# A change to a kernel

A Trainium2 kernel in raw Bass for eight cores. Each change is traced through the code before it is run; then its result is given, and at the end why.

## The inputs

From the reference program:

~~~python
kernel_name = 'mk_seq_postln_d1_jaxref_2048_7a1d29'
def setup_inputs(seed: int = 0):
    np.random.seed(seed)
    _w = jnp.asarray
    def _L0_attn_setup():
        import jax, jax.numpy as jnp
        import numpy as np
        B, T, D = (4, 2048, 2048)
        HS, NH, NG = (128, 16, 4)
        R = NH // NG
        key = jax.random.key(seed)
        ks = jax.random.split(key, 8)
        s = 0.02
        return {'x': jax.random.normal(ks[0], (B, T, D), dtype=jnp.float32), 'WQ': jax.random.normal(ks[1], (HS * NH, D), dtype=jnp.float32) * s, 'bQ': jax.random.normal(ks[2], (HS * NH,), dtype=jnp.float32) * s, 'WK': jax.random.normal(ks[3], (HS * NG, D), dtype=jnp.float32) * s, 'bK': jax.random.normal(ks[4], (HS * NG,), dtype=jnp.float32) * s, 'WV': jax.random.normal(ks[5], (HS * NG, D), dtype=jnp.float32) * s, 'bV': jax.random.normal(ks[6], (HS * NG,), dtype=jnp.float32) * s, 'proj': jax.random.normal(ks[7], (HS * NH, D), dtype=jnp.float32) * s}
    _L0_attn_in = _L0_attn_setup()
    def _L0_ffn_setup():
        import jax, jax.numpy as jnp
        import numpy as np
        B, S, H, I = (1, 64, 2048, 6144)
        def _quantized_matmul(x, w, scale):
            wq = w.astype(jnp.float8_e4m3fn).astype(x.dtype)
            y = jnp.einsum('bsi,io->bso', x, wq)
            return y * scale
        key = jax.random.key(seed)
        ks = jax.random.split(key, 7)
        return {'x': jax.random.normal(ks[0], (B, S, H), dtype=jnp.float32), 'gate_w': jax.random.normal(ks[1], (H, I), dtype=jnp.float32) * 0.02, 'up_w': jax.random.normal(ks[2], (H, I), dtype=jnp.float32) * 0.02, 'down_w': jax.random.normal(ks[3], (I, H), dtype=jnp.float32) * 0.02, 'gate_scale': jax.random.uniform(ks[4], (I,), dtype=jnp.float32, minval=0.5, maxval=1.5), 'up_scale': jax.random.uniform(ks[5], (I,), dtype=jnp.float32, minval=0.5, maxval=1.5), 'down_scale': jax.random.uniform(ks[6], (H,), dtype=jnp.float32, minval=0.5, maxval=1.5)}
    _L0_ffn_in = _L0_ffn_setup()
    _d = {
        "L0_attn_x": _L0_attn_in["x"],
        "L0_attn_WQ": _L0_attn_in["WQ"],
        "L0_attn_bQ": _L0_attn_in["bQ"],
        "L0_attn_WK": _L0_attn_in["WK"],
        "L0_attn_bK": _L0_attn_in["bK"],
        "L0_attn_WV": _L0_attn_in["WV"],
        "L0_attn_bV": _L0_attn_in["bV"],
        "L0_attn_proj": _L0_attn_in["proj"],
        "L0_ffn_gate_w": _L0_ffn_in["gate_w"],
        "L0_ffn_up_w": _L0_ffn_in["up_w"],
        "L0_ffn_down_w": _L0_ffn_in["down_w"],
        "L0_ffn_gate_scale": _L0_ffn_in["gate_scale"],
        "L0_ffn_up_scale": _L0_ffn_in["up_scale"],
        "L0_ffn_down_scale": _L0_ffn_in["down_scale"],
    }
    _x0 = _d["L0_attn_x"]
    _d["L0_attn_x"] = jax.random.normal(jax.random.fold_in(jax.random.key(seed), 1), (4, 2048, 2048), dtype=_x0.dtype)
    del _x0
    return _d
~~~

## The kernel

This version passes the check below. Parts that the changes do not touch are left out, as marked.

~~~python
import contextlib
import itertools
import numpy as np
import ml_dtypes
import concourse.bass as bass
import concourse.mybir as mybir
from concourse.bass_utils import run_bass_kernel_spmd
from concourse.alu_op_type import AluOpType
AF = mybir.ActivationFunctionType
AX = mybir.AxisListType
F32 = mybir.dt.float32
BF16 = mybir.dt.bfloat16
I32 = mybir.dt.int32
ADD, SUB, MUL, MAXOP = AluOpType.add, AluOpType.subtract, AluOpType.mult, AluOpType.max
BAND, BOR = AluOpType.bitwise_and, AluOpType.bitwise_or
INV_SQRT_HS = 0.08838834764831845
B, T, D, I = 4, 2048, 2048, 6144
DC, IC, NQ, NTOK = D // 128, I // 128, 8, 1024
NCORES = 2 * B
CHUNKS = [[0, 3, 4, 7, 8, 11, 12, 15], [1, 2, 5, 6, 9, 10, 13, 14]]
EXT = [256 * (q + 1) for q in range(NQ)]
EXPBITS, HALFBIT = 0x7F800000, 0x00400000
SHIFT = float(2 ** 20)
MAGIC_MIN = 1.5 * 2.0 ** 14
PIECES = [(k, i, p) for i in range(2) for k in "gu" for p in range(2)]
NP_EARLY = len(PIECES)
STEP_P = []
# ... lines 28 to 34 left out
NPC = len(PIECES)
assert NPC == 288
ND_AT = [sum(1 for x in PIECES[:j + 1] if x[0] == "d") for j in range(NPC)]
PIECE = {x: j for j, x in enumerate(PIECES)}
NF0 = 42
SPILL = {x: j for j, x in enumerate((i, h) for i in range(IC) for h in range(2) if h or i >= NF0)}
NX = 96
KV_FIRST = {0: 0, 1: 16, 2: 64, 3: 80}
Q_FIRST = {0: 32, 1: 48}
SQN, XFN, WRN = 6, 4, 4
def phase_of(n):
    for sc, f in KV_FIRST.items():
        if f <= n < f + DC:
            return ("kv", sc, n - f)
    for h, f in Q_FIRST.items():
        if f <= n < f + DC:
            return ("q", h, n - f)
PHASES = [(0, "kv", 0, 0), (16, "kv", 1, 8), (32, "q", 0, 16), (48, "q", 1, 20), (64, "kv", 2, 24), (80, "kv", 3, 32)]
EVICT_AFTER = {f + DC - 1 + 5: (f, kind, k, e0) for f, kind, k, e0 in PHASES if f + DC - 1 + 5 < NX}
EVICT_END = PHASES[-1]
WQ_AT = {12 + (5 * w) // 4: w for w in range(DC)}
RND_A1 = {41: 1, 44: 1, 47: 1, 50: 1, 55: 1, 58: 1, 61: 1, 64: 1}
assert sum(RND_A1.values()) == NP_EARLY
NG = [(EXT[q] + 511) // 512 for q in range(NQ)]
GW = [[min(512, EXT[q] - 512 * g) for g in range(NG[q])] for q in range(NQ)]
G0 = [sum(NG[:q]) for q in range(NQ + 1)]
SCOL = [0, 512, 1024] + [0] * (NQ - 3)
GROUPS = [(q, g) for q in range(NQ) for g in range(NG[q])]
PROJ_AT = [0, 0, 2, 2, 0, 0, 0, 0]
SCORE_AT = [3, 4, 5, 6, 7, None, None, None]
def last_group(n):
    q, g = GROUPS[n]
    return g == NG[q] - 1
def gu_at(i, h):
    return 1 + (i + 2 * h if i < 2 else 2 * i + h)
def build_program():
    nc = bass.Bass("TRN2", target_bir_lowering=False)
    dram = lambda n, s, d, k="ExternalInput": nc.dram_tensor(n, s, d, kind=k).ap()
    x_seq_t = dram("x_seq_t", [D, T], F32)
    x_own_t = dram("x_own_t", [D, NTOK], F32)
    x_own = dram("x_own", [NQ, 128, D], F32)
    wqt = dram("wqt", [D, D], F32)
    wkt = dram("wkt", [D, 512], F32)
# ... lines 78 to 89 left out
    eyeb = dram("eyeb", [128, 128], BF16)
    y = dram("y", [NQ, 128, D], F32, k="ExternalOutput")
    sc_d = dram("sc_d", [48, 128, 2048], BF16, k="Internal")
    sc_x1 = dram("sc_x1", [NQ, 128, D], F32, k="Internal")
    sc_f = dram("sc_f", [2, IC, 128, 1024], BF16, k="Internal")
    es = contextlib.ExitStack()
    BASE = 16512
    def at(n, kb, s, d):
        return nc.alloc_sbuf_tensor_at(n, s, d, offset=BASE + int(kb * 1024))
    def sem(n):
        return es.enter_context(nc.semaphore(n))
    BVI = at("BVI", 0, [128, 512], F32)
    QW = [at(f"QW{p}", 2 + 4 * p, [128, 1024], F32) for p in range(4)]
    QM = [at(f"QM{p}", 18 + 4 * p, [128, 1024], F32) for p in range(2)]
    WG = [at(f"WG{p}", 26 + 8 * p, [128, 2048], BF16) for p in range(2)]
    WU = [at(f"WU{p}", 30 + 8 * p, [128, 2048], BF16) for p in range(2)]
    KH = [at(f"KH{s}", 42 + 16 * s, [128, 2048], BF16) for s in range(4)]
    KL = [at(f"KL{s}", 46 + 16 * s, [128, 2048], BF16) for s in range(4)]
    VH = [at(f"VH{s}", 50 + 16 * s, [128, 2048], BF16) for s in range(4)]
    VL = [at(f"VL{s}", 54 + 16 * s, [128, 2048], BF16) for s in range(4)]
    WKR = [at(f"WKR{i}", 58 + 4 * i, [128, 512], F32) for i in range(WRN)]
    WVR = [at(f"WVR{i}", 60 + 4 * i, [128, 512], F32) for i in range(WRN)]
    WQH = at("WQH", 74, [128, DC * 512], BF16)
    WQL = at("WQL", 90, [128, DC * 512], BF16)
    WQX = [at("WQXa", 106, [128, 2048], F32), at("WQXb", 2, [128, 2048], F32)]
    WQT = at("WQT", 114, [128, 1024], F32)
    WQR = [at(f"WQR{i}", 118 + 2 * i, [128, 512], F32) for i in range(2)]
    QZ = at("QZ", 106, [128, 8 * 2 * 4 * 128], BF16)
    WKH = at("WKH", 122, [128, DC * 512], BF16)
    WKL = at("WKL", 138, [128, DC * 512], BF16)
    WVH = at("WVH", 154, [128, DC * 512], BF16)
    WVL = at("WVL", 170, [128, DC * 512], BF16)
    SQH = [at(f"SQH{i}", 186 + 2 * i, [128, 512], BF16) for i in range(SQN)]
    SQL = [at(f"SQL{i}", 187 + 2 * i, [128, 512], BF16) for i in range(SQN)]
    XF = [at(f"XF{i}", 198 + 2 * i, [128, 512], F32) for i in range(XFN)]
    PSH = at("PSH", 122, [128, 4 * D], BF16)
    PSL = at("PSL", 138, [128, 4 * D], BF16)
# ... lines 127 to 130 left out
    ZHL = at("ZHL", 180, [128, 1024], BF16)
    ZH, ZL = ZHL[:, 0:512], ZHL[:, 512:1024]
    PT = [at(f"PT{i}", 182 + 2 * i, [128, 1024], BF16) for i in range(3)]
    MSK = [at(f"MSK{i}", 188 + i, [128, 512], BF16) for i in range(2)]
    PRJ = [at(f"PRJ{i}", (2, 10, 18, 198)[i], [128, D], F32) for i in range(4)]
    R = [at(f"R{i}", 154 + 8 * i, [128, D], F32) for i in range(2)]
    XNH = [at(f"XNH{i}", 170 + 8 * i, [128, D], BF16) for i in range(2)]
    XNL = [at(f"XNL{i}", 174 + 8 * i, [128, D], BF16) for i in range(2)]
    XO = [at(f"XO{i}", (2, 10, 18, 198, 190, 82, 90, 98)[i], [128, D], F32) for i in range(NQ)]
    XT = [at(f"XT{i}", 42 + 32 * i, [128, 4, 2, DC, 128], BF16) for i in range(2)]
    ZERO = nc.alloc_sbuf_tensor_at("ZERO", [128, 512], BF16, offset=BASE + 196 * 1024)
    GS = [at(f"GS{i}", 190 + 2 * i, [128, 512], F32) for i in range(2)]
    FF = [at(f"FF{i}", 194 + 2 * i, [128, 512], F32) for i in range(2)]
    FO = [at(f"FO{i}", 198 + 2 * i, [128, 1024], BF16) for i in range(2)]
    DO = [at(f"DO{i}", 202 + 2 * i, [128, 1024], BF16) for i in range(2)]
    F0 = [at(f"F0_{i}", 106 + 2 * i, [128, 1024], BF16) for i in range(NF0)]
    WD = [at(f"WD{i}", 2 + 4 * i, [128, 2048], BF16) for i in range(6)]
    DSC = at("DSC", 26, [128, D], F32)
    Y = [at(f"Y{i}", 42 + 8 * i, [128, D], F32) for i in range(4)]
    F0T = at("F0T", 106 + 2 * NF0, [128, 1024 * (IC - NF0)], BF16)
    F1 = [at(f"F1_{g}", (74 if g < 4 else 106) + 8 * g, [128, 4096], BF16) for g in range(12)]
    WDL = WD[0:2] + [at(f"WDL{i}", 106 + 4 * i, [128, 2048], BF16) for i in range(8)] + \
        [at(f"WDL{i}", 34 + 4 * (i - 8), [128, 2048], BF16) for i in range(8, 10)]
    TD = [at(f"TD{i}", 202 + 2 * i, [128, 512], F32) for i in range(2)]
    small = [BASE + 206 * 1024]
    def sm(n, cols, d=F32):
        t = nc.alloc_sbuf_tensor_at(n, [128, cols], d, offset=small[0])
        small[0] += -(-cols * (2 if d == BF16 else 4) // 32) * 32
        assert small[0] <= 229344
        return t
    IDB = sm("IDB", 128, BF16)
    GSC, USC = sm("GSC", IC), sm("USC", IC)
    BQR, BQ8, BQS, BK = sm("BQR", 16), sm("BQ8", 8), sm("BQS", 4), sm("BK", 4)
    NEGM = [sm(f"NEGM{i}", 1) for i in range(2)]
    RS = [sm(f"RS{i}", 4) for i in range(2)]
    RSUM = sm("RSUM", 1)
    RR = [sm(f"RR{i}", 1) for i in range(4)]
    STATS = sm("STATS", 96)
    MV, VE, SD, R0, T1, RSTD, NMR = [sm(n, 8) for n in ("MV", "VE", "SD", "R0", "T1", "RSTD", "NMR")]
    with contextlib.ExitStack() as st:
        PSA = st.enter_context(nc.psum_tensor("PSA", [128, 2048], F32))
        PSB = st.enter_context(nc.psum_tensor("PSB", [128, 2048], F32))
    with contextlib.ExitStack() as st:
        st.enter_context(nc.psum_tensor("PSA_again", [128, 2048], F32))
        TB = [st.enter_context(nc.psum_tensor(f"TB{i}", [128, 1024], BF16)) for i in range(4)]
# ... lines 176 to 193 left out
    s_psh, s_psl = sem("proj_hi"), sem("proj_lo")
    s_xo = [sem(f"xo_in{p}") for p in range(NQ)]
    s_pm, s_ra, s_var, s_sd, s_rstd = sem("out_matmul"), sem("out_added"), sem("var_ready"), sem("std_ready"), sem("rstd_ready")
    s_nh, s_n1, s_nl = sem("xn_hi"), sem("xn_done"), sem("xn_lo")
    s_th = [sem(f"xn_hi_turned{p}") for p in range(2)]
    s_tl = [sem(f"xn_lo_turned{p}") for p in range(2)]
    s_x1o = [sem(f"x1_out{p}") for p in range(2)]
    s_fo = [sem(f"f_out{p}") for p in range(2)]
# ... lines 202 to 210 left out
    def bank_done(e, f, kind, k, b):
        nb = 8 if kind == "kv" else 4
        if b == nb - 1:
            e.wait_ge(s_xd, f + DC)
        else:
            before = sum((7 if p[1] == "kv" else 3) for p in PHASES if p[0] < f)
            e.wait_ge(s_bk7, before + b + 1)
    def qz(q, hl, gg):
        o = ((q * 2 + hl) * 4 + gg) * 128
        return QZ[:, o:o + 128]
    def q_half(h, hl, oc):
        v = QZ[:].rearrange("p (q l g c) -> p q l g c", q=8, l=2, g=4)
        return v[:, 4 * h:4 * h + 4, hl, oc, :]
    def sy(e):
# ... lines 225 to 234 left out
            if n >= XFN:
                e.wait_ge(s_xl, n - XFN + 1)
            src = x_seq_t if kind == "kv" else x_own_t
            e.dma_start(out=XF[n % XFN][:], in_=src[d * 128:(d + 1) * 128, k * 512:(k + 1) * 512]
                        ).then_inc(s_xf[n % XFN], 16)
        e.wait_ge(s_xd, NX - 4)
        for i in range(2):
            e.dma_start(out=MSK[i][:], in_=masks[i]).then_inc(s_msk, 16)
        for q in range(NQ):
            z_turn(e, q)
            if q == 1:
                xo_load(e, 0, s_psl, 1)
                xo_load(e, 1, s_psl, 2)
            if q == 2:
                xo_load(e, 2, s_psl, 3)
                xo_load(e, 3, s_psl, 4)
            if q == 6:
                xo_load(e, 4, s_t, len(GROUPS))
                for t in range(5, NQ):
                    xo_load(e, t, s_pv, len(GROUPS))
        for t in range(NQ):
            e.wait_ge(s_nh, t + 1)
            e.dma_start(out=XT[t // 4][:, t % 4, 0], in_=XNH[t % 2][:], transpose=True).then_inc(s_th[t % 2], 16)
            e.wait_ge(s_n1, t + 1)
            if t < 7:
                e.dma_start(out=sc_x1[t], in_=R[t % 2][:]).then_inc(s_x1o[t % 2], 16)
            e.wait_ge(s_nl, t + 1)
            e.dma_start(out=XT[t // 4][:, t % 4, 1], in_=XNL[t % 2][:], transpose=True).then_inc(s_tl[t % 2], 16)
        e.dma_start(out=sc_x1[7], in_=R[1][:]).then_inc(s_x1o[1], 16)
        for (i, h), m in SPILL.items():
            e.wait_ge(s_fl, 2 * i + h + 1)
            e.dma_start(out=sc_f[h, i], in_=FO[m % 2][:]).then_inc(s_fo[m % 2], 16)
            if i == 46 and h == 1:
                e.wait_ge(s_qd, NPC)
                e.wait_ge(s_st[0], 16 * 48)
                e.wait_ge(s_st[1], 16 * 48)
                for dk in range(6):
                    e.dma_start(out=WD[dk][:], in_=sc_d[dk]).then_inc(s_wd[dk], 16)
                e.wait_ge(s_um, 2 * 47)
                e.dma_start(out=DSC[:], in_=dscb).then_inc(s_ds, 16)
        for m in range(2):
            e.wait_ge(s_fo[m], 16 * (len(SPILL) // 2))
        e.dma_start(out=F0T[:].rearrange("p (i c) -> p i c", c=1024),
                    in_=sc_f[0, NF0:IC].rearrange("i p c -> p i c")).then_inc(s_f0, 16)
        for dk in range(6, 86):
            h, c, g = dk // 48, dk // 12 % 4, dk % 12
            e.wait_ge(s_dt, dk - 5)
            e.dma_start(out=WD[dk % 6][:], in_=sc_d[dk % 48]).then_inc(s_wd[dk % 6], 16)
            if c == 0 and g == 6:
                if h:
                    e.wait_ge(s_yo, 64)
                for t in range(4):
                    e.dma_start(out=Y[t][:], in_=sc_x1[4 * h + t]).then_inc(s_yl, 16)
            if dk in (14, 18, 22, 26):
                f1_load(e, (dk - 14) // 4)
            if 36 + 4 + 6 <= dk < 54:
                f1_load(e, dk - 42)
            if dk == 53:
                y_out(e, 0)
            if dk >= 64 and dk < 74:
                e.dma_start(out=WDL[dk - 62][:], in_=sc_d[dk - 26]).then_inc(s_wl3, 16)
        y_out(e, 1)
        e.wait_ge(s_yo, 16 * 11)
    def z_turn(e, q):
        e.wait_ge(s_zl, q + 1)
        e.dma_start(out=QZ[:, q * 1024:(q + 1) * 1024].rearrange("p (j c) -> p j c", c=128), in_=ZHL[:],
                    transpose=True).then_inc(s_zd, 16)
    def xo_load(e, t, free, n):
        e.wait_ge(free, n)
        e.dma_start(out=XO[t][:], in_=x_own[t]).then_inc(s_xo[t], 16)
    def f1_load(e, g):
        e.dma_start(out=F1[g][:].rearrange("p (i c) -> p i c", c=1024),
                    in_=sc_f[1, 4 * g:4 * g + 4].rearrange("i p c -> p i c")).then_inc(s_f1[g], 16)
    def y_out(e, h):
        for t in range(4):
            if h and t == 3:
                for c in (2, 3):
                    sl = slice(c * 512, (c + 1) * 512)
                    e.wait_ge(s_yv, c - 1)
                    e.dma_start(out=y[7][:, sl], in_=Y[3][:, sl]).then_inc(s_yo, 16)
            else:
                e.wait_ge(s_yn, 4 * h + t + 1)
                e.dma_start(out=y[4 * h + t], in_=Y[t][:]).then_inc(s_yo, 16)
    def gp(e):
        e.dma_start(out=WVR[0][:], in_=wvt[0:128, :]).then_inc(s_wv0, 16)
        for w in range(DC):
            if w < 2:
                e.wait_ge(s_xl, 9 + w)
            else:
                e.wait_ge(s_wqa, w - 1)
            e.dma_start(out=WQX[w % 2][:], in_=wqt[w * 128:(w + 1) * 128, :]).then_inc(s_wq[w % 2], 16)
        def load(j):
            k, i, p = PIECES[j]
            src = {"g": wgate, "u": wup, "d": wdown}[k]
            e.dma_start(out=QW[j % 4][:], in_=src[i][:, p * 1024:(p + 1) * 1024]).then_inc(s_qw[j % 4], 16)
        e.wait_ge(s_wqa, DC)
        for j in range(4):
            load(j)
        for j in range(NP_EARLY):
            e.wait_ge(s_qd, j + 1)
            if j + 4 < NP_EARLY:
                load(j + 4)
        for group in ((0, 1, 2), (3,)):
            for r, gg in itertools.product(range(4), group):
                src = proj[(gg + 4 * r) * 128:(gg + 4 * r + 1) * 128, :]
                if r == 0:
                    if gg == 3:
                        e.wait_ge(s_xl, NX)
                    e.dma_start(out=PRJ[gg][:], in_=src).then_inc(s_pj[gg], 16)
                else:
                    e.wait_ge(s_pj[gg], 16 * r)
                    e.dma_start(out=PRJ[gg][:], in_=src, accum_op=ADD).then_inc(s_pj[gg], 16)
        e.wait_ge(s_ra, 12)
        for j in range(NP_EARLY, NP_EARLY + 4):
            load(j)
        for j in range(NP_EARLY, NPC):
            k, i, p = PIECES[j]
            e.wait_ge(s_qd, j + 1)
            if k == "d":
                m = ND_AT[j] - 1
                e.dma_start(out=sc_d[i][:, p * 1024:(p + 1) * 1024], in_=DO[m % 2][:]).then_inc(s_st[m % 2], 16)
            if j + 4 < NPC:
                load(j + 4)
    def ac(e):
        nv = [0]
        def shift(n, last):
            for j in range(nv[0], min(nv[0] + n, last)):
                e.wait_ge(s_qw[j % 4], 16 * (j // 4 + 1))
                if j >= 2:
                    e.wait_ge(s_qd, j - 1)
                e.activation(QM[j % 2][:], QW[j % 4][:], AF.Copy, bias=0.0, scale=SHIFT).then_inc(s_qv, 1)
            nv[0] = min(nv[0] + n, last)
        e.dma_start(out=XF[0][:], in_=x_seq_t[0:128, 0:512]).then_inc(s_xf[0], 16)
        e.wait_ge(s_zero, 1)
        e.activation(SD[:, 0:1], R0[:, 0:1], AF.Copy)
        def evict_hi(f, kind, k, e0):
            if kind == "kv":
                for b in range(8):
                    bank_done(e, f, kind, k, b)
                    if b < 4:
                        e.activation(KH[k][:, b * 512:(b + 1) * 512], bank[b], AF.Identity,
                                     bias=BK[:, b:b + 1], scale=1.0).then_inc(s_eh, 1)
                    else:
                        e.activation(VH[k][:, (b - 4) * 512:(b - 3) * 512], bank[b], AF.Copy).then_inc(s_eh, 1)
            else:
                if k == 0:
                    e.wait_ge(s_bqs, 1)
                for oc in range(4):
                    bank_done(e, f, kind, k, oc)
                    e.activation(q_half(k, 0, oc), bank[4 * k + oc].rearrange("p (a b) -> p a b", b=128),
                                 AF.Identity, bias=BQS[:, oc:oc + 1], scale=1.0).then_inc(s_eh, 1)
        for n in range(NX):
            if n < DC and n:
                e.wait_ge(s_wr[n % WRN], 32 * (n // WRN + 1) - (16 if n % WRN == 0 else 0))
                e.activation(WKH[:, n * 512:(n + 1) * 512], WKR[n % WRN][:], AF.Copy)
                e.activation(WVH[:, n * 512:(n + 1) * 512], WVR[n % WRN][:], AF.Copy).then_inc(s_wh, 1)
            e.wait_ge(s_xf[n % XFN], 16 * (n // XFN + 1))
            if n >= SQN:
                e.wait_ge(s_xd, n - SQN + 1)
            if n == 5:
                e.wait_ge(s_warm, 1)
            e.activation(SQH[n % SQN][:], XF[n % XFN][:], AF.Copy).then_inc(s_xh, 1)
            if n == 0:
                e.wait_ge(s_wv0, 16)
                e.activation(WVH[:, 0:512], WVR[0][:], AF.Copy).then_inc(s_wh, 1)
            if n == 3:
                for dst, src in ((BQR, bq), (BK, bk), (IDB, eyeb), (GSC, gsc), (USC, usc), (BVI, bvb)):
                    e.dma_start(out=dst[:], in_=src).then_inc(s_const, 16)
            if n - 1 in WQ_AT:
                w = WQ_AT[n - 1]
                e.wait_ge(s_wqr, w + 1)
                e.activation(WQH[:, w * 512:(w + 1) * 512], WQR[w % 2][:], AF.Copy).then_inc(s_wqh, 1)
            if n in EVICT_AFTER:
                e.wait_ge(s_const, 96)
                evict_hi(*EVICT_AFTER[n])
            if n == 38:
                shift(1, NP_EARLY)
            if n in RND_A1:
                shift(1, NP_EARLY)
        evict_hi(*EVICT_END)
        def expo(q, g):
            if g == 0:
                e.wait_ge(s_mx, q + 1)
                if q >= 2:
                    e.wait_ge(s_ph, G0[q - 1])
                    e.wait_ge(s_rr, q - 1)
            w = GW[q][g]
            o = SCOL[q] + g * 512
            e.activation(P32[q % 2][:, g * 512:g * 512 + w], PSA[:, o:o + w], AF.Exp, bias=NEGM[q % 2][:],
                         scale=1.0, accum_out=RS[q % 2][:, g:g + 1]).then_inc(s_ex, 1)
        def pt_copy(q, g):
            n, w = G0[q] + g, GW[q][g]
            e.wait_ge(s_t, n + 1)
            if n >= 3:
                e.wait_ge(s_pv, n - 2)
            e.activation(PT[n % 3][:, 0:2 * w], TB[n % 2][:, 0:2 * w], AF.Copy).then_inc(s_ev, 1)
        expo(0, 0)
        expo(1, 0)
        pt_copy(0, 0)
        expo(2, 0)
        expo(2, 1)
        pt_copy(1, 0)
        for q in range(NQ):
            x = SCORE_AT[q]
            for g in range(NG[q]):
                n = G0[q] + g
                if n + 2 < len(GROUPS):
                    pt_copy(*GROUPS[n + 2])
                if g == 0:
                    for gg in range(sum(PROJ_AT[:q]), sum(PROJ_AT[:q + 1])):
                        e.wait_ge(s_pj[gg], 64)
                        e.activation(PSH[:, gg * D:(gg + 1) * D], PRJ[gg][:], AF.Copy).then_inc(s_psh, 1)
                if x:
                    for k in range(NG[x]) if last_group(n) else ():
                        if k >= min(g, NG[x]):
                            expo(x, k)
                    if not last_group(n) and g < NG[x]:
                        expo(x, g)
            e.wait_ge(s_z, q + 1)
# ... lines 454 to 456 left out
        def norm(t):
            rs, nm = RSTD[:, t % 2:t % 2 + 1], NMR[:, t % 2:t % 2 + 1]
            e.wait_ge(s_rstd, t + 1)
            if t == 1:
                e.wait_ge(s_zd, 16 * NQ)
            if t >= 2:
                e.wait_ge(s_th[t % 2], 16 * (t // 2))
            e.activation(XNH[t % 2][:], R[t % 2][:], AF.Identity, bias=nm, scale=rs).then_inc(s_nh, 1)
            e.activation(R[t % 2][:], R[t % 2][:], AF.Identity, bias=nm, scale=rs).then_inc(s_n1, 1)
        for t in range(NQ):
            e.wait_ge(s_var, t + 1)
            e.activation(SD[:, t % 2:t % 2 + 1], VE[:, t % 2:t % 2 + 1], AF.Sqrt).then_inc(s_sd, 1)
            norm(t)
        def silu(k):
            i, h = k // 2, k % 2
            e.wait_ge(s_gm, gu_at(i, h))
            if k >= 2:
                e.wait_ge(s_f, k - 1)
            e.activation(GS[h][:], bank[4 * (i % 2) + h], AF.Silu, scale=GSC[:, i:i + 1]).then_inc(s_gs, 1)
        def f_hi(k):
            i, h = k // 2, k % 2
            e.wait_ge(s_f, k + 1)
            m = SPILL.get((i, h))
            if m is not None and m >= 2:
                e.wait_ge(s_fo[m % 2], 16 * (m // 2))
            if k == 48:
                e.wait_ge(s_x1o[0], 64)
                e.wait_ge(s_x1o[1], 64)
            e.activation(f_slot(i, h)[:, 0:512], FF[h][:], AF.Copy).then_inc(s_fh, 1)
# ... lines 486 to 510 left out
    def f_slot(i, h):
        m = SPILL.get((i, h))
        return F0[i] if m is None else FO[m % 2]
    def dv(e):
        nr = [0]
        def rnd(n):
            for j in range(nr[0], nr[0] + n):
# ... lines 518 to 531 left out
                e.drain()
                e.scalar_tensor_tensor(w[:], m[:], MAGIC_MIN, w[:], MAXOP, SUB)
                e.drain()
                e.scalar_tensor_tensor(out, m[:], MAGIC_MIN, w[:], MAXOP, SUB).then_inc(s_qd, 1)
            nr[0] += n
        def evict_lo(f, kind, k, e0):
            if kind == "kv":
                for b in range(8):
                    e.wait_ge(s_eh, e0 + b + 1)
                    if b < 4:
                        e.scalar_tensor_tensor(KL[k][:, b * 512:(b + 1) * 512], bank[b], BK[:, b:b + 1],
                                               KH[k][:, b * 512:(b + 1) * 512], ADD, SUB).then_inc(s_el, 1)
                    else:
                        o = (b - 4) * 512
                        e.tensor_tensor(VL[k][:, o:o + 512], bank[b], VH[k][:, o:o + 512], SUB).then_inc(s_el, 1)
            else:
                for oc in range(4):
                    e.wait_ge(s_eh, e0 + oc + 1)
                    e.scalar_tensor_tensor(q_half(k, 1, oc), bank[4 * k + oc].rearrange("p (a b) -> p a b", b=128),
                                           BQS[:, oc:oc + 1], q_half(k, 0, oc), ADD, SUB).then_inc(s_el, 1)
        def wq_lo(w):
            e.wait_ge(s_wqh, w + 1)
            e.tensor_tensor(WQL[:, w * 512:(w + 1) * 512], WQR[w % 2][:], WQH[:, w * 512:(w + 1) * 512], SUB
                            ).then_inc(s_wql, 1)
        e.memset(R0[:], 0.0)
        e.memset(ZERO[:], 0.0).then_inc(s_zero, 1)
        for n in range(NX):
            if n == 0:
                e.wait_ge(s_wr[0], 16)
                e.tensor_copy(WKH[:, 0:512], WKR[0][:])
                e.drain()
                e.tensor_tensor(WKL[:, 0:512], WKR[0][:], WKH[:, 0:512], SUB).then_inc(s_wk0, 1)
                e.wait_ge(s_xh, 1)
                e.tensor_tensor(SQL[0][:], XF[0][:], SQH[0][:], SUB).then_inc(s_xl, 1)
                e.wait_ge(s_wh, 1)
                e.tensor_tensor(WVL[:, 0:512], WVR[0][:], WVH[:, 0:512], SUB).then_inc(s_wl, 1)
                continue
            if n < DC:
                sl = slice(n * 512, (n + 1) * 512)
                e.wait_ge(s_wh, n + 1)
                e.tensor_tensor(WKL[:, sl], WKR[n % WRN][:], WKH[:, sl], SUB)
                e.tensor_tensor(WVL[:, sl], WVR[n % WRN][:], WVH[:, sl], SUB).then_inc(s_wl, 1)
            e.wait_ge(s_xh, n + 1)
            e.tensor_tensor(SQL[n % SQN][:], XF[n % XFN][:], SQH[n % SQN][:], SUB).then_inc(s_xl, 1)
            if n - 2 in WQ_AT:
                wq_lo(WQ_AT[n - 2])
            if n in WQ_AT:
                w = WQ_AT[n]
                wx = WQX[w % 2]
                e.wait_ge(s_wq[w % 2], 16 * (w // 2 + 1))
                if w:
                    e.wait_ge(s_wqr, w)
                e.tensor_tensor(WQT[:], wx[:, 0:1024], wx[:, 1024:2048], ADD).then_inc(s_wqa, 1)
                if w >= 2:
                    e.wait_ge(s_wql, w - 1)
                e.drain()
                e.tensor_tensor(WQR[w % 2][:], WQT[:, 0:512], WQT[:, 512:1024], ADD).then_inc(s_wqr, 1)
            if n == 11:
                e.wait_ge(s_const, 96)
                e.tensor_tensor(BQ8[:], BQR[:, 0:8], BQR[:, 8:16], ADD)
                e.tensor_single_scalar(BVI[:], BVI[:], INV_SQRT_HS, MUL)
                e.drain()
                e.tensor_tensor(BQS[:], BQ8[:, 0:4], BQ8[:, 4:8], ADD).then_inc(s_bqs, 1)
                e.drain()
            if n in EVICT_AFTER:
                evict_lo(*EVICT_AFTER[n])
            if n in RND_A1:
                rnd(1)
        evict_lo(*EVICT_END)
        def rowmax(q):
            e.wait_ge(s_s, q + 1)
            if q >= 2:
                e.wait_ge(s_ex, G0[q - 1])
            e.tensor_reduce(NEGM[q % 2][:], PSA[:, SCOL[q]:SCOL[q] + EXT[q]], AX.X, MAXOP, negate=True
                            ).then_inc(s_mx, 1)
        def p_split(q, first, end):
            for g in range(first, min(end, NG[q])):
                sl = slice(g * 512, g * 512 + GW[q][g])
                e.wait_ge(s_ex, G0[q] + g + 1)
                if q >= 2:
                    e.wait_ge(s_t, G0[q - 2] + min(g, NG[q - 2] - 1) + 1)
                ph, pl = PHh[q % 2], PLl[q % 2]
                e.tensor_copy(ph[:, sl], P32[q % 2][:, sl])
                e.drain()
                e.tensor_tensor(pl[:, sl], P32[q % 2][:, sl], ph[:, sl], SUB).then_inc(s_ph, 1)
            if end < NG[q]:
                return
            e.tensor_reduce(RSUM[:], RS[q % 2][:, 0:NG[q]], AX.X, ADD)
            e.drain()
            e.reciprocal(RR[q % 4][:], RSUM[:])
            e.drain()
            e.tensor_single_scalar(RR[q % 4][:], RR[q % 4][:], INV_SQRT_HS, MUL).then_inc(s_rr, 1)
            e.drain()
        def proj_lo(gg):
            e.wait_ge(s_psh, gg + 1)
            sl = slice(gg * D, (gg + 1) * D)
            e.tensor_tensor(PSL[:, sl], PRJ[gg][:], PSH[:, sl], SUB).then_inc(s_psl, 1)
        rowmax(0)
        rowmax(1)
        p_split(0, 0, 4)
        p_split(1, 0, 4)
        rowmax(2)
        for q in range(NQ):
            for gg in range(sum(PROJ_AT[:q]), sum(PROJ_AT[:q + 1])):
                proj_lo(gg)
            if q + 2 < NQ:
                p_split(q + 2, 0, 3)
            if SCORE_AT[q]:
                rowmax(SCORE_AT[q])
            if q + 2 < NQ and NG[q + 2] > 3:
                p_split(q + 2, 3, 4)
            e.wait_ge(s_pv, G0[q + 1])
            if q:
                e.wait_ge(s_zh, q)
                e.wait_ge(s_zl, q)
            e.scalar_tensor_tensor(Z32[:], z_bank(q), RR[q % 4][:], BVI[:], MUL, ADD).then_inc(s_z, 1)
            e.drain()
            e.wait_ge(s_zh, q + 1)
            e.tensor_tensor(ZL, Z32[:], ZH, SUB).then_inc(s_zl, 1)
        def newton(c, done):
            cc = slice(c, c + 1)
            e.reciprocal(R0[:, cc], SD[:, cc])
            e.drain()
            e.tensor_tensor(T1[:, cc], R0[:, cc], R0[:, cc], MUL)
            e.drain()
            e.tensor_tensor(T1[:, cc], T1[:, cc], VE[:, cc], MUL)
            e.drain()
            e.tensor_scalar(T1[:, cc], T1[:, cc], -0.5, 1.5, MUL, ADD)
            e.drain()
            e.tensor_tensor(RSTD[:, cc], R0[:, cc], T1[:, cc], MUL)
            e.drain()
            e.scalar_tensor_tensor(NMR[:, cc], MV[:, 0:1], -1.0, RSTD[:, cc], MUL, MUL).then_inc(done, 1)
        def xn_lo(t):
            e.wait_ge(s_n1, t + 1)
            if t >= 2:
                e.wait_ge(s_tl[t % 2], 16 * (t // 2))
            e.tensor_tensor(XNL[t % 2][:], R[t % 2][:], XNH[t % 2][:], SUB).then_inc(s_nl, 1)
        for t in range(NQ):
            e.wait_ge(s_xo[t], 16)
            if t >= 2:
                e.wait_ge(s_x1o[t % 2], 16 * (t // 2))
            for c in range(4):
                sl = slice(c * 512, (c + 1) * 512)
                e.wait_ge(s_pm, 4 * t + c + 1)
                e.tensor_tensor(R[t % 2][:, sl], bank[c], XO[t][:, sl], ADD).then_inc(s_ra, 1)
                e.drain()
                e.bn_stats(STATS[:, 6 * c:6 * c + 6], R[t % 2][:, sl])
                if c == 2 and t:
                    xn_lo(t - 1)
            e.drain()
            e.bn_aggr(MV[:, 0:2], STATS[:, 0:24])
            e.drain()
            e.tensor_single_scalar(VE[:, t % 2:t % 2 + 1], MV[:, 1:2], 1e-5, ADD).then_inc(s_var, 1)
            e.wait_ge(s_sd, t + 1)
            e.drain()
            newton(t % 2, s_rstd)
        xn_lo(7)
        for i in range(IC + 1):
            if i:
                for k in (2 * i - 2, 2 * i - 1):
                    h = k % 2
                    e.wait_ge(s_um, gu_at(i - 1, h))
                    e.wait_ge(s_gs, k + 1)
                    if k >= 2:
                        e.wait_ge(s_fh, k - 1)
                        e.wait_ge(s_fl, k - 1)
                    e.scalar_tensor_tensor(FF[h][:], bank[4 * ((i - 1) % 2) + 2 + h], USC[:, i - 1:i], GS[h][:],
                                           MUL, MUL).then_inc(s_f, 1)
                e.drain()
                for k in (2 * i - 2, 2 * i - 1):
                    h = k % 2
                    f = f_slot(i - 1, h)
                    e.wait_ge(s_fh, k + 1)
                    e.tensor_tensor(f[:, 512:1024], FF[h][:], f[:, 0:512], SUB).then_inc(s_fl, 1)
            if i < IC:
                rnd(STEP_P[i] - nr[0])
        def last_tile(e):
            for p in range(2):
                sl = slice(1536 + 256 * p, 1792 + 256 * p)
                cs = slice(256 * p, 256 * p + 256)
                b = bank[last_bank(d_bank(3), 3, cs)]
                e.wait_ge(s_dt, 84 + 4 + p)
                e.tensor_tensor(TD[1][:, cs], b[:, cs], DSC[:, sl], MUL).then_inc(s_de, 1)
                e.drain()
                e.tensor_tensor(Y[3][:, sl], Y[3][:, sl], TD[1][:, cs], ADD)
                e.drain()
            e.bn_stats(STATS[:, 90:96], Y[3][:, 1536:2048])
            e.drain()
            e.bn_aggr(MV[:, 0:2], STATS[:, 72:96])
            e.drain()
            e.tensor_single_scalar(VE[:, 7:8], MV[:, 1:2], 1e-5, ADD).then_inc(s_v2, 1)
            e.wait_ge(s_sd2, 8)
            e.drain()
            newton(7, s_r2)
            e.drain()
            for c in (2, 3):
                sl = slice(c * 512, (c + 1) * 512)
                e.tensor_scalar(Y[3][:, sl], Y[3][:, sl], RSTD[:, 7:8], NMR[:, 7:8], MUL, ADD).then_inc(s_yv, 1)
        for h in range(2):
            if h == 0:
                e.wait_ge(s_ds, 16)
                for m in range(2):
                    e.wait_ge(s_st[m], 16 * 48)
            e.wait_ge(s_yl, 64 * (h + 1))
            for c in range(4):
                sl = slice(c * 512, (c + 1) * 512)
                for t in range(4):
                    if h and c == 3 and t == 3:
                        last_tile(e)
                        continue
                    if h and c == 3:
                        e.wait_ge(s_dt, 84 + t + 1)
                    elif t == 3:
                        e.wait_ge(s_dt, h * 48 + c * 12 + 12)
                    else:
                        e.wait_ge(s_dm, 3 * (4 * h + c) + t + 1)
                    e.tensor_tensor(TD[t % 2][:], bank[d_bank(c) + t], DSC[:, sl], MUL).then_inc(s_de, 1)
                    e.drain()
                    e.tensor_tensor(Y[t][:, sl], Y[t][:, sl], TD[t % 2][:], ADD)
                    e.drain()
                    e.bn_stats(STATS[:, 24 * t + 6 * c:24 * t + 6 * c + 6], Y[t][:, sl])
                    if c == 3:
                        e.drain()
                        e.bn_aggr(MV[:, 0:2], STATS[:, 24 * t:24 * t + 24])
                        e.drain()
                        e.tensor_single_scalar(VE[:, 4 + t:5 + t], MV[:, 1:2], 1e-5, ADD).then_inc(s_v2, 1)
                        e.wait_ge(s_sd2, 4 * h + t + 1)
                        e.drain()
                        newton(4 + t, s_r2)
    def last_bank(b0, t, cs):
        return b0 + t if t < 3 or cs.start == 0 else 4 - b0
    def d_bank(c):
        return 4 * (c % 2)
    def z_bank(q):
        return PSB[:, 1024 + 512 * (q % 2):1536 + 512 * (q % 2)]
    def pe(e):
        e.wait_ge(s_zero, 1)
        for j in range(16):
            mm = e.matmul(bank[7], ZERO[:, 0:128], ZERO[:], start=j == 0, stop=j == 15)
        mm.then_inc(s_warm, 1)
        for n in range(NX):
            kind, k, d = phase_of(n)
            f, _, _, e0 = [p for p in PHASES if p[0] <= n][-1]
            if n == 0:
                e.wait_ge(s_wk0, 1)
            elif n < DC:
                e.wait_ge(s_wl, n + 1)
            if kind == "q":
                e.wait_ge(s_wql, d + 1)
            e.wait_ge(s_xl, n + 1)
            xh, xl = SQH[n % SQN], SQL[n % SQN]
            st, sp = d == 0, d == DC - 1
            if kind == "kv":
                for oc in range(4):
                    if st and k:
                        e.wait_ge(s_el, {1: 0, 2: 16, 3: 24}[k] + oc + 1)
                    sl = slice(d * 512 + oc * 128, d * 512 + (oc + 1) * 128)
# ... lines 789 to 796 left out
                for ss in range(4):
                    if st and k:
                        e.wait_ge(s_el, {1: 4, 2: 20, 3: 28}[k] + ss + 1)
                    sl = slice(ss * 128, (ss + 1) * 128)
# ... lines 801 to 820 left out
        def scores(q):
# ... lines 822 to 825 left out
            for g in range(NG[q]):
# ... lines 827 to 835 left out
                for oc in range(4):
                    kh, kl = KH[g][:, oc * 512:oc * 512 + w], KL[g][:, oc * 512:oc * 512 + w]
                    e.matmul(out, qz(q, 0, oc), kh, start=oc == 0, stop=False)
                    e.matmul(out, qz(q, 0, oc), kl, start=False, stop=False)
                    mm = e.matmul(out, qz(q, 1, oc), kh, start=False, stop=oc == 3 and not last)
                if last:
                    e.matmul(out, IDB[:], MSK[q % 2][:, 0:w], start=False, stop=True).then_inc(s_s, 1)
# ... lines 843 to 855 left out
        def values(q, g):
            n, w = G0[q] + g, GW[q][g]
            e.wait_ge(s_ev, n + 1)
            if g == 0 and q >= 2:
                e.wait_ge(s_z, q - 1)
            nj = w // 128
            out = z_bank(q)
            for j in range(nj):
                ph, pl = PT[n % 3][:, j * 128:(j + 1) * 128], PT[n % 3][:, w + j * 128:w + (j + 1) * 128]
                vh, vl = VH[g][:, j * 512:(j + 1) * 512], VL[g][:, j * 512:(j + 1) * 512]
                e.matmul(out, ph, vh, start=g == 0 and j == 0, stop=False)
                e.matmul(out, ph, vl, start=False, stop=False)
                mm = e.matmul(out, pl, vh, start=False, stop=g == NG[q] - 1 and j == nj - 1)
            mm.then_inc(s_pv, 1)
        scores(0)
# ... lines 871 to 874 left out
        for n, (q, g) in enumerate(GROUPS):
            values(q, g)
            if n + 2 < len(GROUPS):
                p_transpose(*GROUPS[n + 2])
            if g == 0 and SCORE_AT[q]:
                scores(SCORE_AT[q])
        def project(t, cols):
# ... lines 882 to 885 left out
            for c in cols:
                if t:
                    e.wait_ge(s_ra, 4 * (t - 1) + c + 1)
                for gg in range(4):
                    zh, zl = qz(t, 0, gg), qz(t, 1, gg)
# ... lines 891 to 894 left out
                mm.then_inc(s_pm, 1)
        for t in range(NQ):
            project(t, range(4))
        def gate_up(i, k, halves):
# ... lines 899 to 901 left out
            for h in halves:
                if i == 0:
                    e.wait_ge(s_ra, 28 + 2 * k + h + 1)
                    for p in range(2):
                        e.wait_ge(s_th[p], 32 * (h + 1))
                        e.wait_ge(s_tl[p], 32 * (h + 1))
                elif i == 1:
                    e.wait_ge(s_ev, len(GROUPS))
                    e.wait_ge(s_z, NQ)
                elif i >= 2:
                    e.wait_ge((s_gs, s_f)[k], 2 * (i - 2) + h + 1)
# ... lines 913 to 924 left out
        def last_chunk(b0):
            for t, cs in [(t, slice(0, 512)) for t in range(3)] + [(3, slice(0, 256)), (3, slice(256, 512))]:
                for i in range(IC):
                    g, ii = i // 4, i % 4
                    if t == 0 and ii == 0:
                        if g < 2:
                            e.wait_ge(s_wd[g], 16 * 15)
# ... lines 932 to 935 left out
                    out = bank[last_bank(b0, t, cs)][:, cs]
                    if i == 0 and cs.start:
                        e.wait_ge(s_de, 25)
                    e.matmul(out, F1[g][:, o:o + 128], w, start=i == 0, stop=False)
                    mm = e.matmul(out, F1[g][:, o + 512:o + 640], w, start=False, stop=i == IC - 1)
                mm.then_inc(s_dt, 1)
        for h in range(2):
            for c in range(4):
                b0 = d_bank(c)
                if h == 0 and c < 2:
                    e.wait_ge(s_gs, 94 + 2 * c)
                    e.wait_ge(s_f, 94 + 2 * c)
                else:
                    e.wait_ge(s_de, 16 * h + 4 * (c - 1))
                if h and c == 3:
                    last_chunk(b0)
                    continue
                for g in range(12):
                    dk = h * 48 + c * 12 + g
                    e.wait_ge(s_wd[dk % 6], 16 * (dk // 6 + 1))
                    if c == 0 and h:
                        e.wait_ge(s_f1[g], 16)
                    for ii in range(4):
                        i = 4 * g + ii
                        if h == 0 and c == 0:
                            e.wait_ge(s_fl, 2 * i + 1)
                            if i == NF0:
# ... lines 963 to 965 left out
                        for t in range(4):
# ... lines 967 to 969 left out
                            mm = e.matmul(bank[b0 + t], fl, w, start=False, stop=i == IC - 1)
                            if i == IC - 1 and t < 3:
                                mm.then_inc(s_dm, 1)
                    mm.then_inc(s_dt, 1)
# ... lines 974 to 981 left out
def make_core_inputs(X, WQ, bQ, WK, bK, WV, bV, PRJ, GW_, UW, DW, GS_, US, DS):
# ... lines 983 to 986 left out
    def by_column(w):
        return w.reshape(DC, 128, IC, 128).transpose(2, 1, 0, 3).reshape(IC, 128, 2048)
# ... lines 989 to 1010 left out
    for core in range(NCORES):
# ... lines 1012 to 1014 left out
        maps.append({
            "x_seq_t": np.ascontiguousarray(X[b].T),
            "x_own_t": np.ascontiguousarray(own.T),
            "x_own": own.reshape(NQ, 128, D),
            "masks": mask[m], **shared,
        })
    return maps
def assemble_output(results):
    Y = np.zeros((B, T, D), dtype=np.float32)
    for core, res in enumerate(results):
        b, m = core // 2, core % 2
        yc = np.asarray(res["y"]).reshape(NQ, 128, D)
        for lq, j in enumerate(CHUNKS[m]):
            Y[b, j * 128:(j + 1) * 128] = yc[lq]
    return Y
# ... lines 1030 to 1046 left out
~~~

## The check

Each version is built for the chip and then run in the instruction-level simulator with its race detector on. The run must end, and the outputs must be finite and agree with the reference within bounds. A version can fail by a data race, a semaphore race, a deadlock, NaN or inf, wrong values, a read of memory that it has not written, or a refusal by the build. The simulator fills memory that was never written with NaN and refuses most reads of bytes that still belong to an earlier tile. The race detector takes semaphore waits and drains, with what follows from them, as order. Queue order serves between TensorE's matmuls and transposes, except in the row-tile case below; on another engine it does not order a compute instruction's write after an earlier compute instruction's read, whatever the distance. It also counts as data races, when nothing orders them, two engines on one PSUM bank and 32-partition quadrant, reads included; two matmuls from different row tiles of one tiling mode into one bank and quadrant; and two Pool instructions in which different Q7 cores both read or both write the same 16 partitions, the cores being counted from each operand's start partition. A wait on an engine's compute instruction covers its earlier compute instructions. Most reads of SBUF or PSUM bytes last written under another tensor's name are refused, padding included.

## Change 1, to the kernel above

~~~diff
--- before.py
+++ after.py
@@ -327,6 +327,11 @@
             k, i, p = PIECES[j]
             src = {"g": wgate, "u": wup, "d": wdown}[k]
             e.dma_start(out=QW[j % 4][:], in_=src[i][:, p * 1024:(p + 1) * 1024]).then_inc(s_qw[j % 4], 16)
+        def xn_lo(t):
+            e.wait_ge(s_n1, t + 1)
+            if t >= 2:
+                e.wait_ge(s_tl[t % 2], 16 * (t // 2))
+            e.tensor_tensor(XNL[t % 2][:], R[t % 2][:], XNH[t % 2][:], SUB).then_inc(s_nl, 1)
         e.wait_ge(s_wqa, DC)
         for j in range(4):
             load(j)
@@ -344,9 +349,12 @@
                 else:
                     e.wait_ge(s_pj[gg], 16 * r)
                     e.dma_start(out=PRJ[gg][:], in_=src, accum_op=ADD).then_inc(s_pj[gg], 16)
-        e.wait_ge(s_ra, 12)
-        for j in range(NP_EARLY, NP_EARLY + 4):
-            load(j)
+        for t in range(NQ):
+            if t == 4:
+                e.wait_ge(s_ra, 12)
+                for j in range(NP_EARLY, NP_EARLY + 4):
+                    load(j)
+            xn_lo(t)
         for j in range(NP_EARLY, NPC):
             k, i, p = PIECES[j]
             e.wait_ge(s_qd, j + 1)
@@ -661,11 +669,6 @@
             e.tensor_tensor(RSTD[:, cc], R0[:, cc], T1[:, cc], MUL)
             e.drain()
             e.scalar_tensor_tensor(NMR[:, cc], MV[:, 0:1], -1.0, RSTD[:, cc], MUL, MUL).then_inc(done, 1)
-        def xn_lo(t):
-            e.wait_ge(s_n1, t + 1)
-            if t >= 2:
-                e.wait_ge(s_tl[t % 2], 16 * (t // 2))
-            e.tensor_tensor(XNL[t % 2][:], R[t % 2][:], XNH[t % 2][:], SUB).then_inc(s_nl, 1)
         for t in range(NQ):
             e.wait_ge(s_xo[t], 16)
             if t >= 2:
@@ -676,8 +679,6 @@
                 e.tensor_tensor(R[t % 2][:, sl], bank[c], XO[t][:, sl], ADD).then_inc(s_ra, 1)
                 e.drain()
                 e.bn_stats(STATS[:, 6 * c:6 * c + 6], R[t % 2][:, sl])
-                if c == 2 and t:
-                    xn_lo(t - 1)
             e.drain()
             e.bn_aggr(MV[:, 0:2], STATS[:, 0:24])
             e.drain()
@@ -685,7 +686,6 @@
             e.wait_ge(s_sd, t + 1)
             e.drain()
             newton(t % 2, s_rstd)
-        xn_lo(7)
         for i in range(IC + 1):
             if i:
                 for k in (2 * i - 2, 2 * i - 1):
~~~

### Trace

1. Hunks in order.
   - The first adds `xn_lo` to `gp`: it waits on s_n1 and s_tl, reads R and XNH, writes XNL and increments s_nl.
   - The second replaces the single `s_ra` wait with a loop of eight `xn_lo(t)`. The QW loads of pieces 8 to 11 now sit before `xn_lo(4)`.
   - The third deletes the DVE definition.
   - The fourth deletes the DVE call at `c == 2 and t`.
   - The fifth deletes `xn_lo(7)` from DVE.

2. Is the operand set legal on the Pool engine? `XNL[t % 2][:], R[t % 2][:], XNH[t % 2][:]` all lie in SBUF: XNL0 at 174 KiB, R0 at 154, XNH0 at 170, each [128, 2048]. None is in PSUM, which Pool could not touch. Each Q7 core reads and writes its own 16 partitions. Elementwise subtract is an ordinary Pool operation, so nothing is refused here.

3. Can the loop block? `xn_lo(0)` needs s_n1 >= 1, which needs projection of tile 0. The PRJ loads that projection depends on were issued earlier on the same queue. `xn_lo(2)` needs s_tl[0] >= 16, from the sync transpose of XNL0, which follows s_nl >= 1. At t=4, `e.wait_ge(s_ra, 12)` asks for tiles 0 to 2, and s_n1 >= 4 already implies those. DVE uses pieces 8 onward only after its tile loop. Counts of s_nl end at 8, as sync expects. No cycle appears.

4. Are the input bytes ready? R and XNH come from ACT: `...then_inc(s_nh, 1)`, then the in-place `...then_inc(s_n1, 1)`. Pool waits s_n1 >= t+1, which covers both. For XNL, earlier users of 174 and 182 KiB (PT among them) are finished before PE's s_pm, which leads through DVE's s_rstd to ACT's s_n1. Rewriting XNL[t%2] waits on s_tl. These accesses are ordered.

5. Next, who overwrites R after Pool reads it? DVE writes `R[t % 2][:, sl], bank[c], XO[t][:, sl]`. Before the change, the subtract for tile 0 ran on DVE during tile 1, at c=2, with drains before tile 2. Now the question is what orders Pool's read of R[0] in `xn_lo(0)` before DVE's tile-2 write of R[0].

6. DVE's waits before that write are s_xo[2] >= 16, `e.wait_ge(s_x1o[t % 2], 16 * (t // 2))` with value 16 on s_x1o[0], and s_pm >= 9. In `sy`, tile 0 runs: s_nh >= 1, high transpose, s_n1 >= 1, the sc_x1[0] store that raises s_x1o[0], and only then `e.wait_ge(s_nl, t + 1)`. The store is therefore issued without regard to `xn_lo(0)`. Both readers start from the same s_n1.

7. Could another path carry the order? The XO[2] load was issued before sync's tile loop. DVE's last ACT wait is s_sd >= 2, set after `norm(0)`; ACT's waits up to there contain no s_nl or s_tl. PE reaches s_pm 9 through printed s_ra waits on DVE; some lines of `project` are left out, but those shown name nothing from Pool's subtract, and project's own inputs are QZ and PSH/PSL. So the write of tile 2 and Pool's read of tile 0 are unordered.

8. A middle trip, tile 5 writing R[1]: s_x1o[1] >= 32 means the store of tile 3 finished. Sync passed s_nl >= 3 before that store, proving `xn_lo(2)`, not `xn_lo(3)`, complete. The gap remains one tile short. Last, tile 7 against `xn_lo(5)`: s_x1o[1] >= 48 proves only `xn_lo(4)`.

9. XNH has the same loss. `norm(2)` writes XNH[0] after s_rstd >= 3 and `e.wait_ge(s_th[t % 2], 16 * (t // 2))`, that is, the high transpose of tile 0. Formerly s_rstd >= 3 from DVE also proved its earlier `xn_lo(0)` done. With the reader on Pool, s_rstd proves nothing about it, and `xn_lo(0)` may still be reading XNH[0].

10. Later reuse of these bytes by F0 is safer: s_nl leads through sync to s_tl, and `gate_up` waits s_tl >= 32*(h+1), which reaches ACT through s_gm. That part closes.

11. Weighing: inputs, counts and legality hold. The move dropped the implicit DVE order that protected R and XNH from overwriting. The first unordered pair is DVE's tile-2 write of R[0] against Pool's tile-0 read, with XNH[0] in `norm(2)` next. Stale or overwritten values are possible only on slow Pool schedules, while the missing order exists on every schedule. The forecast is a data race reported on R.

Verdict before the run: it fails with a data race (chance of passing: 4 in 100).

### Result

The version failed with a data race.

~~~text
RaceCondition: Single-core race (core 0)
WRITE(R0_125) without proper synchronization with prior op READ(R0_125) which is Pool instruction #46, but this WRITE is only synchronized with Pool instructions through #4.
Prior Instruction I-19444 :  PL TensorTensor out=[dt.bfloat16@XNL0_129_set:[[2048, 128], [1, 2048]]] in=[dt.float32@R0_125_set:[[2048, 128], [1, 2048]], dt.bfloat16@XNH0_127_set:[[2048, 128], [1, 2048]]] op=AluOpType.subtract  update:S[xn_lo]++1
Current Instruction I-14074 : DVE TensorTensor out=[dt.float32@R0_125_set:[[2048, 128], [1, 512]]] in=[dt.float32@PSA_set:[[2048, 128], [1, 512]], dt.float32@XO2_133_set:[[2048, 128], [1, 512]]] op=AluOpType.add  update:S[out_added]++1
~~~

## Trying a fix

Step 6 found this fault: Pool instruction #46 reads `R0_125` into `XNL0_129`, while DVE's add with `XO2_133` is synchronized with Pool only through #4. DVE must wait for `xn_lo(t - 2)` before tile t; its `s_rstd` then also covers step 9's XNH.

~~~diff
--- before.py
+++ after.py
@@ -673,4 +673,5 @@
             e.wait_ge(s_xo[t], 16)
             if t >= 2:
+                e.wait_ge(s_nl, t - 1)
                 e.wait_ge(s_x1o[t % 2], 16 * (t // 2))
             for c in range(4):
~~~

At tile t, `s_nl >= t - 1` proves Pool's subtract of tile t - 2 finished before DVE rewrites R, and `s_rstd` carries that order to ACT's XNH write. The new wait could close a cycle, but `xn_lo(t - 2)` needs only norms and transposes of earlier tiles, and Pool's `s_ra` wait of 12 needs tile 2 alone. A dependence in a left-out line on the old DVE wait for `s_n1` is the remaining risk, a small one. Chance of passing: 90 in 100.

The patched version passed the check.

The run confirms that one wait in DVE's tile loop clears the race and closes no cycle; the patched version was not run on a chip. It cures the fault: the order that the move dropped is back, and the subtract stays on Pool. Given up is Pool's freedom to lag, since its tile t - 2 subtract must finish before DVE starts adding tile t. One phrase above is loose: Pool's `s_ra` wait of 12 asks for tiles 0 to 2, not tile 2 alone. It still closes no cycle, since tile 6 is the first whose new wait needs a subtract behind it, `xn_lo(4)`.

## Why change 1 failed

A write over a buffer needs an order after each reader of it, and a count raised for one reader proves another finished only if something orders it after that one. At tile t, `s_x1o` proves the store of tile t - 2 and, through sync's earlier `s_nl` wait, subtracts only up to `xn_lo(t - 3)`; at tile 2 it proves none. In the passing kernel `xn_lo(t - 1)` ran on DVE during tile t, and the `e.drain()` calls before tile t + 1 protected R.

A chip would be exposed too: the Trainium skill's architecture page says engines run in parallel, synchronised only by semaphores, and calls unsynchronised access to the same memory a real hazard. The failing version was not run on a chip.

The trace in hindsight. The forecast was right and by the real cause. Steps 5 and 6 decided it, and step 8 recounts correctly what `s_x1o[1]` proves at tiles 5 and 7.

Step 9's second fault, XNH rewritten by `norm(2)`, is sound in the code, though no message names it; the patched version lacks it, since `s_rstd` then follows the new wait.

Step 7 touched left-out lines of `project`, and the message closes that doubt with "only synchronized with Pool instructions through #4". The patched version's pass settles, for the simulator, the doubts on operand legality and deadlock in steps 2 and 3.

To carry over. When a reader of a double-buffered tile moves to another engine, list each later writer of the tiles it reads and find the wait that proves this reader finished; a count raised by a different reader of the same tile does not prove it, unless that count is itself ordered after this reader's end.
